# A change to a kernel

A Trainium2 kernel in Tile. Each change is traced through the code before it is run; then its result is given, and at the end why.

## The inputs

From the reference program:

~~~python
kernel_name = 'mk_adj_preln_d1_adj_512_d36d89'
def setup_inputs(seed: int = 0):
    np.random.seed(seed)
    _w = jnp.asarray
    def _rec_inputs():
        import jax
        import jax.numpy as jnp
        _gk = jax.random.key(seed)
        x = -0.0002928 + 1 * jax.random.normal(jax.random.fold_in(_gk, 1), (16, 1024, 512), jnp.float32)
        _w = (1.0 + jnp.arange(1024, dtype=jnp.float32)) ** -0.5
        _w = _w / _w.mean()
        _pij = jnp.clip(0.00390625 * _w[:, None] * _w[None, :], 0.0, 1.0)
        _a = jax.random.uniform(jax.random.fold_in(_gk, 2), (1024, 1024)) < _pij
        _a = jnp.logical_or(_a, jnp.eye(1024, dtype=bool))
        _af = _a.astype(jnp.float32)
        adj = _af
        return x, adj
    x, adj = _rec_inputs()
    def _L0_gnn_setup():
        import jax, jax.numpy as jnp
        import numpy as np
        B, N, D = (4, 2048, 512)
        H, HD = (8, 64)
        key = jax.random.key(seed)
        ks = jax.random.split(key, 6)
        x = jax.random.normal(ks[0], (B, N, D), dtype=jnp.float32)
        adj = (jax.random.uniform(ks[1], (N, N)) < 0.1).astype(jnp.float32)
        adj = jnp.maximum(adj, jnp.eye(N, dtype=jnp.float32))
        s = 0.02
        Wq = jax.random.normal(ks[2], (D, H * HD), dtype=jnp.float32) * s
        Wk = jax.random.normal(ks[3], (D, H * HD), dtype=jnp.float32) * s
        Wv = jax.random.normal(ks[4], (D, H * HD), dtype=jnp.float32) * s
        bq = jnp.zeros((H * HD,), dtype=jnp.float32)
        bk = jnp.zeros((H * HD,), dtype=jnp.float32)
        bv = jnp.zeros((H * HD,), dtype=jnp.float32)
        return {'x': x, 'adj': adj, 'Wq': Wq, 'bq': bq, 'Wk': Wk, 'bk': bk, 'Wv': Wv, 'bv': bv}
    _L0_gnn_all = _L0_gnn_setup()
    _L0_gnn_in = {k: v for k, v in _L0_gnn_all.items() if k in ('Wq', 'bq', 'Wk', 'bk', 'Wv', 'bv', )}
    del _L0_gnn_all
    return {
        "x": x,
        "adj": adj,
        "L0_gnn_Wq": _L0_gnn_in["Wq"],
        "L0_gnn_bq": _L0_gnn_in["bq"],
        "L0_gnn_Wk": _L0_gnn_in["Wk"],
        "L0_gnn_bk": _L0_gnn_in["bk"],
        "L0_gnn_Wv": _L0_gnn_in["Wv"],
        "L0_gnn_bv": _L0_gnn_in["bv"],
    }
~~~

## The kernel

This version passes the check below. Lines that stand in the diff are not repeated here, as marked.

~~~python
from contextlib import ExitStack
import concourse.bass as bass
import concourse.tile as tile
from concourse import mybir
from concourse.bass import ts
# ... lines 6 to 12 stand in the diff
AX = mybir.AxisListType
P = 128
H = 8
HD = 64
EPS = 1e-5
# ... lines 18 to 250 stand in the diff
    NT, NH, DC = N // P, N // 512, D // P
    TH = NT // NH
    with ExitStack() as ctx:
        pool = lambda name, bufs=1, **k: ctx.enter_context(tc.tile_pool(name=name, bufs=bufs, **k))
        const = pool("g_const")
        one = pool("g_one")
        work = pool("g_work", 2)
        ps = pool("g_ps", 2, space=bass.MemoryType.PSUM)
        ident = const.tile([P, P], F32, tag="ident", name="g_ident")
        make_identity(nc, ident)
        minus_half = const.tile([P, 1], F32, tag="mhalf", name="g_minus_half")
        nc.gpsimd.memset(minus_half, -0.5)
        W, bias = {}, {}
        for name, w, vec in (("k", Wk, bk), ("q", Wq, bq), ("v", Wv, bv)):
            W[name] = const.tile([P, DC, H * HD], F32, tag="w" + name, name="g_w" + name)
            nc.sync.dma_start(W[name], w.rearrange("(c p) n -> p c n", p=P))
            if name == "v":
                bias[name] = const.tile([P, H * HD], F32, tag="bv", name="g_bv_rows")
                src = bass.AP(tensor=vec.tensor, offset=vec.offset, ap=[[0, P], [1, H * HD]])
            else:
                bias[name] = const.tile([P, DC], F32, tag="b" + name, name=f"g_b{name}_cols")
                src = vec.rearrange("(c p) -> p c", p=P)
            nc.sync.dma_start(bias[name], src)
        mask = const.tile([P, NT, N], F32, tag="mask", name="g_mask")
        for t in range(NT):
            nc.sync.dma_start(mask[:, t, :], adj[ts(t, P), :])
            nc.vector.tensor_scalar(mask[:, t, :], mask[:, t, :], 0.0, BIG, op0=ALU.is_equal, op1=ALU.mult)
        with tc.For_i(0, B, 1) as b:
            X = one.tile([P, NT, D], F32, tag="x", name="g_x")
            nc.sync.dma_start(X, x[bass.ds(b, 1), :, :].rearrange("o (t p) d -> p (o t) d", p=P))
            HT = one.tile([P, DC, N], F32, tag="hT", name="g_hT")
            for t in range(NT):
                st = work.tile([P, nc.vector.BN_STATS_DIM], F32, tag="st", name=f"g_st_{t}")
                mv = work.tile([P, nc.vector.BN_AGGR_DIM], F32, tag="mv", name=f"g_mv_{t}")
                rstd = work.tile([P, 1], F32, tag="rstd", name=f"g_rstd_{t}")
                nc.vector.bn_stats(st, X[:, t, :])
                nc.vector.bn_aggr(mv, st)
                nc.vector.tensor_scalar_add(rstd, mv[:, 1:2], EPS)
                nc.gpsimd.tensor_tensor(rstd, rstd, minus_half, ALU.pow)
                hn = work.tile([P, D], F32, tag="hn", name=f"g_hn_{t}")
                nc.vector.tensor_scalar(hn, X[:, t, :], mv[:, 0:1], rstd, op0=ALU.subtract, op1=ALU.mult)
                pt = ps.tile([P, DC, P], F32, tag="a", name=f"g_pht_{t}")
                for c in range(DC):
                    nc.tensor.transpose(pt[:, c, :], hn[:, ts(c, P)], ident)
                nc.scalar.activation(HT[:, :, ts(t, P)], pt, AF.Relu)
            QT = one.tile([P, DC, N], F32, tag="qT", name="g_qT")
            KT = one.tile([P, DC, N], F32, tag="kT", name="g_kT")
            V = one.tile([P, NT, H * HD], F32, tag="v", name="g_v")
            for name, dst in (("q", QT), ("k", KT)):
                for p in range(DC):
                    for hf in range(NH):
                        acc = ps.tile([P, 512], F32, tag="a", name=f"g_p{name}_{p}_{hf}")
                        for c in range(DC):
                            nc.tensor.matmul(acc, W[name][:, c, ts(p, P)], HT[:, c, ts(hf, 512)], start=(c == 0), stop=(c == DC - 1))
                        d, bcol = dst[:, p, ts(hf, 512)], bias[name][:, p : p + 1]
                        if name == "q":
                            nc.vector.tensor_scalar(d, acc, bcol, -(HD**-0.5), op0=ALU.add, op1=ALU.mult)
                        else:
                            nc.scalar.activation(d, acc, AF.Identity, bias=bcol)
            for t in range(NT):
                acc = ps.tile([P, 512], F32, tag="a", name=f"g_pv_{t}")
                for c in range(DC):
                    nc.tensor.matmul(acc, HT[:, c, ts(t, P)], W["v"][:, c, :], start=(c == 0), stop=(c == DC - 1))
                nc.vector.tensor_add(V[:, t, :], acc, bias["v"])
            for it in range(NT):
                inv = work.tile([P, H], F32, tag="sum", name=f"g_sum_{it}")
                o = work.tile([P, D], F32, tag="o", name=f"g_o_{it}")
                for h in range(H):
                    p, rows = h // 2, slice((h % 2) * HD, (h % 2) * HD + HD)
                    sc = ps.tile([P, NH, 512], F32, tag="s", name=f"g_s_{it}_{h}", bufs=1)
                    for hf in range(NH):
                        nc.tensor.matmul(sc[:, hf, :], QT[rows, p, ts(it, P)], KT[rows, p, ts(hf, 512)], start=True, stop=True)
                    s = work.tile([P, N], F32, tag="S", name=f"g_S_{it}_{h}")
                    nmax = work.tile([P, 1], F32, tag="nmax", name=f"g_nmax_{it}_{h}")
                    nc.vector.tensor_tensor_reduce(
                        s, sc.rearrange("p a b -> p (a b)"), mask[:, it, :], 1.0, 3.0e38, ALU.add, ALU.min, nmax
                    )
                    nc.scalar.activation(s, s, AF.Exp, bias=nmax, scale=-1.0, accum_out=inv[:, h : h + 1])
                    pt = work.tile([P, NT, P], F32, tag="PT", name=f"g_PT_{it}_{h}")
                    for g in range(NT // 4):
                        pp = ps.tile([P, 4, P], F32, tag="a", name=f"g_pt_{it}_{h}_{g}")
                        for j in range(4):
                            nc.tensor.transpose(pp[:, j, :], s[:, ts(4 * g + j, P)], ident)
                        nc.vector.tensor_copy(pt[:, 4 * g : 4 * g + 4, :], pp)
                    po = ps.tile([P, HD], F32, tag="o", name=f"g_po_{it}_{h}")
                    for t in range(NT):
                        nc.tensor.matmul(po, pt[:, t, :], V[:, t, ts(h, HD)], start=(t == 0), stop=(t == NT - 1))
                    nc.vector.tensor_copy(o[:, ts(h, HD)], po)
                nc.vector.reciprocal(inv, inv)
                nc.vector.tensor_mul(
                    o.rearrange("p (h d) -> p h d", h=H),
                    o.rearrange("p (h d) -> p h d", h=H),
                    inv[:, :, None].to_broadcast([P, H, HD]),
# ... lines 344 to 364 stand in the diff
    ctx: ExitStack,
    tc: tile.TileContext,
    x: bass.AP,
    adj: bass.AP,
    Wq: bass.AP,
    bq: bass.AP,
    Wk: bass.AP,
    bk: bass.AP,
    Wv: bass.AP,
    bv: bass.AP,
    out: bass.AP,
# ... lines 376 to 386 stand in the diff
_INS = ["x", "adj", "L0_gnn_Wq", "L0_gnn_bq", "L0_gnn_Wk", "L0_gnn_bk", "L0_gnn_Wv", "L0_gnn_bv"]
_OUTS = [((16, 1024, 512), "float32")]
def kernel(**inputs):
    import numpy as _np
    import concourse.bacc as _bacc
    import concourse.tile as _tile
    from concourse import mybir as _mybir
    from concourse.bass_utils import run_bass_kernel_spmd as _run
    nc = _bacc.Bacc("TRN2", target_bir_lowering=False, num_devices=1)
    arrays, args = {}, []
    for name in _INS:
        a = _np.ascontiguousarray(inputs[name])
        arrays[f"in_{name}_dram"] = a
        args.append(nc.dram_tensor(f"in_{name}_dram", a.shape, _mybir.dt.from_np(a.dtype), kind="ExternalInput").ap())
    for i, (shape, dtype) in enumerate(_OUTS):
        dt = _mybir.dt.from_np(_np.dtype(dtype))
        args.append(nc.dram_tensor(f"out_{i}_dram", shape, dt, kind="ExternalOutput").ap())
    with _tile.TileContext(nc) as tc:
        gnn_attention_kernel(tc, *args)
    r = _run(nc, [arrays], core_ids=[0])
    got = tuple(r.results[0][f"out_{i}_dram"] for i in range(len(_OUTS)))
    return got[0]
~~~

## The check

Each version is built for the chip and then run in the instruction-level simulator with its race detector on. The run must end, and the outputs must be finite and agree with the reference within bounds. A version can fail by a data race, a semaphore race, a deadlock, NaN or inf, wrong values, a read of memory that it has not written, or a refusal by the build. The simulator fills memory that was never written with NaN and refuses most reads of bytes that still belong to an earlier tile. Tile gives a tile its slot at its first write; tiles of one tag take their slots in the order in which the code first writes them, while other ready work may be reordered; a deadlock over slots is found when the kernel is built. The race detector takes semaphore waits and drains, with what follows from them, as order. Queue order serves between TensorE's matmuls and transposes, except in the row-tile case below; on another engine it does not order a compute instruction's write after an earlier compute instruction's read, whatever the distance. It also counts as data races, when nothing orders them, two engines on one PSUM bank and 32-partition quadrant, reads included; two matmuls from different row tiles of one tiling mode into one bank and quadrant; and two Pool instructions in which different Q7 cores both read or both write the same 16 partitions, the cores being counted from each operand's start partition. A wait on an engine's compute instruction covers its earlier compute instructions. Most reads of SBUF or PSUM bytes last written under another tensor's name are refused, padding included.

## Change 1, to the kernel above

~~~diff
--- before.py
+++ after.py
@@ -6,7 +6,6 @@
 from concourse.masks import make_identity
 from concourse._compat import with_exitstack
 F32 = mybir.dt.float32
-BF16 = mybir.dt.bfloat16
 I32 = mybir.dt.int32
 AF = mybir.ActivationFunctionType
 ALU = mybir.AluOpType
@@ -18,233 +17,361 @@
 BIG = 1e9
 SUM_MAX = 2.0**40
 SUM_MIN = 2.0**-30
-def main_path(tc, x, adj, Wq, bq, Wk, bk, Wv, bv, out, sums):
+CAPS = (11, 8, 6, 5, 4, 4, 3, 2)
+PIECE = 5
+PIECES = 17
+LIST = CAPS[0] + PIECE * PIECES
+UNITS = ((0, 0, 6), (-1, 0, 5), (0, 6, 5), (1, 0, 4), (1, 4, 4), (2, 0, 6), (3, 0, 5), (4, 0, 4), (5, 0, 4), (6, 0, 3), (7, 0, 2))
+UMAX = max(n for _, _, n in UNITS)
+SLOTS = sum(n for _, _, n in UNITS)
+def main_path(tc, x, adj, Wq, bq, Wk, bk, Wv, bv, out, sums, cover):
     nc = tc.nc
     B, N, D = x.shape
     NT = N // P
-    NH = N // 512
-    TH = NT // NH
     DC = D // P
-    ITS = DC * NH
+    NU = len(UNITS)
+    x_rows = x.rearrange("b n d -> (b n) d")
+    out_rows = out.rearrange("b n d -> (b n) d")
+    on = bass.IndirectOffsetOnAxis
     with ExitStack() as ctx:
         pool = lambda name, bufs=1, **k: ctx.enter_context(tc.tile_pool(name=name, bufs=bufs, **k))
         const = pool("const")
-        xpool = pool("xpool", 4)
-        hpool = pool("hpool", 4)
-        kqpool = pool("kqpool", 2)
-        vpool = pool("vpool", 2)
-        ppool = pool("ppool", 12)
-        apool = pool("apool", 2)
+        xpool = pool("xpool", 14)
+        hpool = pool("hpool", 2)
+        htpool = pool("htpool", 12)
+        kvpool = pool("kvpool", 3)
+        gpool = pool("gpool", 3)
         work = pool("work", 2)
         small = pool("small", 4)
+        wpool = pool("wpool", 3)
+        dram = pool("dram", 3, space=bass.MemoryType.DRAM)
         psum = bass.MemoryType.PSUM
-        ps_s = pool("ps_s", 2, space=psum)
-        ps_o = pool("ps_o", 1, space=psum)
+        ps_h = pool("ps_h", 1, space=psum)
+        ps_kv = pool("ps_kv", 2, space=psum)
+        ps_q = pool("ps_q", 2, space=psum)
         ps_a = pool("ps_a", 2, space=psum)
-        X, HT, Q, K, V = {}, {}, {}, {}, {}
-        def load_x(b, t):
-            X[b, t] = xpool.tile([P, D], F32, tag="x", name=f"x_{b}_{t}")
-            nc.sync.dma_start(X[b, t], x[b, ts(t, P), :])
-        for t in range(2):
-            load_x(0, t)
+        ps_n = pool("ps_n", 1, space=psum)
+        def adj_tile(name):
+            return gpool.tile([P, 4, N], F32, tag="g", name=name)
+        adj_a = [adj_tile(f"adj_{g}") for g in range(NT // 4)]
+        for t in range(NT):
+            nc.sync.dma_start(adj_a[t // 4][:, t % 4, :], adj[ts(t, P), :])
         ident = const.tile([P, P], F32, tag="ident", name="ident")
         make_identity(nc, ident)
-        ones = const.tile([P, HD], F32, tag="ones", name="ones")
-        nc.gpsimd.memset(ones, 1.0)
         minus_half = const.tile([P, 1], F32, tag="mhalf", name="minus_half")
         nc.gpsimd.memset(minus_half, -0.5)
+        rows = gpool.tile([P, 5, N], F32, tag="g", name="rows")
+        iota, key_row, rank_row, from_end, junk = (rows[:, k, :] for k in range(5))
+        nc.gpsimd.iota(iota, pattern=[[1, N]], base=0, channel_multiplier=0, allow_small_or_imprecise_dtypes=True)
+        place = const.tile([P, NT], F32, tag="place", name="place")
+        nc.gpsimd.iota(place, pattern=[[P, NT]], base=0, channel_multiplier=1, allow_small_or_imprecise_dtypes=True)
+        below = const.tile([P, P], F32, tag="below", name="below")
+        nc.vector.tensor_scalar(below, iota[:, :P], place[:, 0:1], None, op0=ALU.is_gt)
         W = {}
         bias = {}
-        for name, w, vec in (("k", Wk, bk), ("q", Wq, bq), ("v", Wv, bv)):
+        for name, w, vec in (("k", Wk, bk), ("v", Wv, bv), ("q", Wq, bq)):
             W[name] = const.tile([P, DC, H * HD], F32, tag="w" + name, name="w" + name)
             nc.sync.dma_start(W[name], w.rearrange("(c p) n -> p c n", p=P))
-            if name == "v":
-                bias[name] = const.tile([P, H * HD], F32, tag="bv", name="bv_rows")
-                src = bass.AP(tensor=vec.tensor, offset=vec.offset, ap=[[0, P], [1, H * HD]])
-            else:
-                bias[name] = const.tile([P, DC], F32, tag="b" + name, name=f"b{name}_cols")
-                src = vec.rearrange("(c p) -> p c", p=P)
-            nc.sync.dma_start(bias[name], src)
-        mask = const.tile([P, NT, N], BF16, tag="mask", name="mask")
-        def make_mask(qt):
-            row = ppool.tile([P, N], F32, tag="p", name=f"adj_{qt}")
-            nc.sync.dma_start(row, adj[ts(qt, P), :])
-            nc.vector.tensor_scalar(row, row, 0.0, -BIG * HD**0.5, op0=ALU.is_equal, op1=ALU.mult)
-            for g in range(NT // 4):
-                pt = ps_a.tile([P, 4, P], F32, tag="acc", name=f"pmask_{qt}_{g}")
+            bias[name] = const.tile([P, H * HD], F32, tag="b" + name, name=f"b{name}_rows")
+            nc.sync.dma_start(bias[name], bass.AP(tensor=vec.tensor, offset=vec.offset, ap=[[0, P], [1, H * HD]]))
+        degree = const.tile([P, NT], F32, tag="degree", name="degree")
+        key = const.tile([P, NT], F32, tag="key", name="key")
+        rank = const.tile([P, NT], F32, tag="rank", name="rank")
+        perm_f = const.tile([P, NT], F32, tag="perm_f", name="perm_f")
+        perm = const.tile([P, NT], I32, tag="perm", name="perm")
+        for t in range(NT):
+            nc.vector.tensor_scalar(
+                junk, adj_a[t // 4][:, t % 4, :], 0.0, None, op0=ALU.not_equal, op1=ALU.add, accum_out=degree[:, t : t + 1]
+            )
+        nc.vector.scalar_tensor_tensor(key, degree, float(N), place, op0=ALU.mult, op1=ALU.subtract)
+        def as_row(row, col, name):
+            for half in range(2):
+                pt = ps_q.tile([P, 4, P], F32, tag="q", name=f"p_{name}_{half}")
                 for j in range(4):
-                    nc.tensor.transpose(pt[:, j, :], row[:, ts(4 * g + j, P)], ident)
-                nc.scalar.copy(mask[:, 4 * g : 4 * g + 4, ts(qt, P)], pt)
-        def norm(b, t):
+                    t = 4 * half + j
+                    nc.tensor.transpose(pt[:, j, :], col[:, t : t + 1].to_broadcast([P, P]), ident)
+                nc.scalar.copy(row[:, ts(half, 512)], pt.rearrange("p j q -> p (j q)"))
+        as_row(key_row, key, "key_row")
+        for t in range(NT):
+            nc.vector.tensor_scalar(
+                junk, key_row, key[:, t : t + 1], None, op0=ALU.is_gt, op1=ALU.add, accum_out=rank[:, t : t + 1]
+            )
+        as_row(rank_row, rank, "rank_row")
+        for t in range(NT):
+            nc.vector.scalar_tensor_tensor(
+                junk, rank_row, place[:, t : t + 1], iota, op0=ALU.is_equal, op1=ALU.mult, accum_out=perm_f[:, t : t + 1]
+            )
+            nc.vector.tensor_copy(perm[:, t : t + 1], perm_f[:, t : t + 1])
+        X, HN, HT, KV, ST = {}, {}, {}, {}, {}
+        def load_x(n):
+            b, t = divmod(n, NT)
+            X[n] = xpool.tile([P, D], F32, tag="x", name=f"x_{b}_{t}")
+            nc.gpsimd.indirect_dma_start(
+                out=X[n][:], out_offset=None, in_=x_rows, in_offset=on(ap=perm[:, t : t + 1], axis=0), element_offset=b * N * D
+            )
+        def stats(n):
+            b, t = divmod(n, NT)
             st = small.tile([P, nc.vector.BN_STATS_DIM], F32, tag="st", name=f"st_{b}_{t}")
             mv = small.tile([P, nc.vector.BN_AGGR_DIM], F32, tag="mv", name=f"mv_{b}_{t}")
             rstd = small.tile([P, 1], F32, tag="rstd", name=f"rstd_{b}_{t}")
-            shift = small.tile([P, 1], F32, tag="shift", name=f"shift_{b}_{t}")
-            nc.vector.bn_stats(st, X[b, t])
+            nc.vector.bn_stats(st, X[n])
             nc.vector.bn_aggr(mv, st)
             nc.vector.tensor_scalar_add(rstd, mv[:, 1:2], EPS)
             nc.gpsimd.tensor_tensor(rstd, rstd, minus_half, ALU.pow)
+            ST[n] = mv, rstd
+        def norm(n):
+            b, t = divmod(n, NT)
+            mv, rstd = ST.pop(n)
+            shift = small.tile([P, 1], F32, tag="shift", name=f"shift_{b}_{t}")
             nc.vector.scalar_tensor_tensor(shift, mv[:, 0:1], -1.0, rstd, op0=ALU.mult, op1=ALU.mult)
-            nc.scalar.activation(X[b, t], X[b, t], AF.Relu, bias=shift, scale=rstd)
-        def flip(b, t):
-            hf, tt = divmod(t, TH)
-            if tt == 0:
-                HT[b, hf] = hpool.tile([P, DC, 512], F32, tag="hT", name=f"hT_{b}_{hf}")
-            pt = ps_a.tile([P, DC, P], F32, tag="acc", name=f"pht_{b}_{t}")
-            hn = X.pop((b, t))
+            HN[n] = hpool.tile([P, D], F32, tag="h", name=f"h_{b}_{t}")
+            nc.scalar.activation(HN[n], X[n], AF.Relu, bias=shift, scale=rstd)
+        def flip(n):
+            b, t = divmod(n, NT)
+            hn = HN.pop(n)
+            pt = ps_h.tile([P, DC, P], F32, tag="pht", name=f"pht_{b}_{t}")
             for c in range(DC):
                 nc.tensor.transpose(pt[:, c, :], hn[:, ts(c, P)], ident)
-            nc.scalar.copy(HT[b, hf][:, :, ts(tt, P)], pt)
-        def proj_k(b, p, hf):
-            if hf == 0:
-                K[b, p] = kqpool.tile([P, N], F32, tag="k", name=f"kT_{b}_{p}")
-            acc = ps_a.tile([P, 512], F32, tag="acc", name=f"pk_{b}_{p}_{hf}")
+            HT[n] = htpool.tile([P, DC, P], F32, tag="hT", name=f"hT_{b}_{t}")
+            nc.scalar.copy(HT[n], pt)
+        def project(pt, name, n):
             for c in range(DC):
-                nc.tensor.matmul(acc, W["k"][:, c, ts(p, P)], HT[b, hf][:, c, :], start=(c == 0), stop=(c == DC - 1))
-            nc.scalar.activation(K[b, p][:, ts(hf, 512)], acc, AF.Identity, bias=bias["k"][:, p : p + 1])
-        def proj_q(b, p, hf):
-            Q[b, p, hf] = kqpool.tile([P, 512], F32, tag="q", name=f"qT_{b}_{p}_{hf}", bufs=3)
-            acc = ps_a.tile([P, 512], F32, tag="acc", name=f"pq_{b}_{p}_{hf}")
-            for c in range(DC):
-                nc.tensor.matmul(acc, W["q"][:, c, ts(p, P)], HT[b, hf][:, c, :], start=(c == 0), stop=(c == DC - 1))
-            nc.vector.tensor_scalar(Q[b, p, hf], acc, bias["q"][:, p : p + 1], None, op0=ALU.add)
-        def proj_v(b, t):
+                nc.tensor.matmul(pt, HT[n][:, c, :], W[name][:, c, :], start=(c == 0), stop=(c == DC - 1))
+        def proj_kv(n):
+            b, t = divmod(n, NT)
             if t == 0:
-                V[b] = vpool.tile([P, NT, H * HD], F32, tag="v", name=f"v_{b}")
-            hf, tt = divmod(t, TH)
-            acc = ps_a.tile([P, 512], F32, tag="acc", name=f"pv_{b}_{t}")
-            for c in range(DC):
-                nc.tensor.matmul(acc, HT[b, hf][:, c, ts(tt, P)], W["v"][:, c, :], start=(c == 0), stop=(c == DC - 1))
-            nc.vector.tensor_add(V[b][:, t, :], acc, bias["v"])
-        PR, ACC, OT, RS, XR = {}, {}, {}, {}, {}
-        def where(i):
-            b, j = divmod(i, ITS)
-            return b, j // NH, j % NH
-        def scores(i, kt):
-            b, p, qh = where(i)
-            ps = ps_s.tile([P, 2, 512], F32, tag="s", name=f"ps_{i}_{kt}")
-            for r in range(2):
-                rows = slice(r * HD, r * HD + HD)
-                nc.tensor.matmul(ps[:, r, :], K[b, p][rows, ts(kt, P)], Q[b, p, qh][rows, :], start=True, stop=True)
-            pr = PR[i, kt] = ppool.tile([P, 2, 512], F32, tag="p", name=f"p_{i}_{kt}")
-            m = mask[:, kt, ts(qh, 512)]
-            nc.vector.tensor_tensor(pr, ps, m[:, None, :].to_broadcast([P, 2, 512]), ALU.add)
-            nc.scalar.activation(pr, pr, AF.Exp, scale=HD**-0.5)
-            if kt == 1:
-                ACC[i] = apool.tile([P, 2, 512], F32, tag="a", name=f"a_{i}")
-                nc.gpsimd.tensor_tensor(ACC[i], PR[i, 0], pr, ALU.add)
-            elif kt > 1:
-                nc.gpsimd.tensor_tensor(ACC[i], ACC[i], pr, ALU.add)
-        def weighted_sum(i):
-            b, p, qh = where(i)
-            po = ps_o.tile([P, 512], F32, tag="o", name=f"po_{i}")
-            for kt in range(NT):
-                pr = PR.pop((i, kt))
-                for r in range(2):
-                    rows = slice(r * HD, r * HD + HD)
-                    nc.tensor.matmul(
-                        po[rows, :],
-                        V[b][:, kt, p * P + r * HD : p * P + r * HD + HD],
-                        pr[:, r, :],
-                        start=(kt == 0),
-                        stop=(kt == NT - 1),
-                    )
-            pr_sum = ps_o.tile([P, 512], F32, tag="r", name=f"pr_{i}")
-            acc = ACC.pop(i)
-            for r in range(2):
-                rows = slice(r * HD, r * HD + HD)
-                nc.tensor.matmul(pr_sum[rows, :], ones, acc[:, r, :], start=True, stop=True)
-            OT[i] = work.tile([P, 512], F32, tag="ot", name=f"ot_{i}")
-            nc.scalar.copy(OT[i], po)
-            RS[i] = work.tile([P, 512], F32, tag="rs", name=f"rs_{i}")
-            nc.scalar.copy(RS[i], pr_sum)
-            XR[i] = work.tile([P, TH, P], F32, tag="xr", name=f"xr_{i}")
-            nc.sync.dma_start(XR[i], rows_of(x, i))
-        def rows_of(a, i):
-            b, p, qh = where(i)
-            return a[b, ts(qh, 512), ts(p, P)].rearrange("(t q) d -> q t d", q=P)
-        def finish(i):
-            pt = ps_a.tile([P, TH, P], F32, tag="acc", name=f"prt_{i}")
-            rs = RS.pop(i)
-            for t in range(TH):
-                nc.tensor.transpose(pt[:, t, :], rs[:, ts(t, P)], ident)
-            s = sums[:, i, :]
-            nc.vector.tensor_scalar(s.rearrange("q (t r) -> q t r", r=2), pt[:, :, 0:P:HD], 2.0**-60, None, op0=ALU.max)
-            inv = small.tile([P, 2 * TH], F32, tag="inv", name=f"inv_{i}")
+                KV[b] = dram.tile([N, 2 * D], F32, tag="kv", name=f"kv_{b}")
+            kv = kvpool.tile([P, 2, D], F32, tag="kvt", name=f"kvt_{b}_{t}")
+            for j, name in enumerate("kv"):
+                pt = ps_kv.tile([P, D], F32, tag="pkv", name=f"p{name}_{b}_{t}")
+                project(pt, name, n)
+                nc.vector.tensor_tensor(kv[:, j, :], pt, bias[name], ALU.add)
+            nc.sync.dma_start(KV[b][ts(t, P), :], kv.rearrange("p j d -> p (j d)"))
+        spot = const.tile([P, SLOTS], F32, tag="spot", name="spot")
+        index = const.tile([P, SLOTS], I32, tag="index", name="index")
+        mask = const.tile([P, SLOTS], F32, tag="mask", name="mask")
+        first_col = {}
+        col = 0
+        for tile_, first, count in UNITS:
+            first_col[tile_, first] = col
+            col += count
+        owner = const.tile([P, P], F32, tag="owner", name="owner")
+        owner_t = const.tile([P, P], F32, tag="owner_t", name="owner_t")
+        def spread(t, found):
+            for tile_, first, count in UNITS:
+                if tile_ == t:
+                    c = first_col[t, first]
+                    nc.vector.tensor_copy(spot[:, c : c + count], found[:, first : first + count])
+        def make_lists():
+            nc.vector.tensor_scalar(from_end, rank_row, -1.0, float(N), op0=ALU.mult, op1=ALU.add)
+            adj_p = [adj_tile(f"adj_sorted_{g}") for g in range(NT // 4)]
+            for t in range(NT):
+                row = adj_p[t // 4][:, t % 4, :]
+                nc.gpsimd.indirect_dma_start(out=row, out_offset=None, in_=adj, in_offset=on(ap=perm[:, t : t + 1], axis=0))
+                nc.vector.scalar_tensor_tensor(row, row, 0.0, from_end, op0=ALU.not_equal, op1=ALU.mult)
+                if t:
+                    found = small.tile([P, 8], F32, tag="found", name=f"found_{t}")
+                    nc.vector.max(found, row)
+                    spread(t, found)
+            row = adj_p[0][:, 0, :]
+            found = const.tile([P, LIST + 1], F32, tag="found0", name="found_0")
+            for k in range(LIST // 8):
+                nc.vector.max(found[:, ts(k, 8)], row)
+                if k < LIST // 8 - 1:
+                    nc.vector.match_replace(row, found[:, ts(k, 8)], row, 0.0)
+            spread(0, found)
+            rest = found[:, CAPS[0] : LIST]
+            flag = small.tile([P, PIECES], F32, tag="flag", name="flag")
+            count = small.tile([P, 1], F32, tag="count", name="count")
+            nc.vector.tensor_scalar(
+                flag, rest.rearrange("p (c k) -> p c k", k=PIECE)[:, :, 0], 0.0, None, op0=ALU.is_gt, op1=ALU.add, accum_out=count
+            )
+            before = ps_n.tile([P, 1], F32, tag="n", name="p_before")
+            nc.tensor.matmul(before, below, count, start=True, stop=True)
+            begin = found[:, LIST : LIST + 1]
+            nc.vector.tensor_copy(begin, before)
+            end = small.tile([P, 1], F32, tag="end", name="end")
+            nc.vector.tensor_tensor(end, begin, count, ALU.add)
+            nc.vector.tensor_scalar(owner, iota[:, :P], end, None, op0=ALU.is_lt)
+            nc.vector.scalar_tensor_tensor(owner, iota[:, :P], begin, owner, op0=ALU.is_ge, op1=ALU.mult)
+            p_ot = ps_h.tile([P, P], F32, tag="pht", name="p_owner_t")
+            nc.tensor.transpose(p_ot, owner, ident)
+            nc.scalar.copy(owner_t, p_ot)
+            width = LIST + 1 - CAPS[0]
+            p_list = ps_n.tile([P, width], F32, tag="n", name="p_list")
+            nc.tensor.matmul(p_list, owner, found[:, CAPS[0] : LIST + 1], start=True, stop=True)
+            part = small.tile([P, 1], F32, tag="part", name="part")
+            nc.vector.tensor_tensor(part, place[:, 0:1], p_list[:, width - 1 : width], ALU.subtract)
+            pick = small.tile([P, PIECES], F32, tag="pick", name="pick")
+            nc.vector.tensor_scalar(pick, iota[:, :PIECES], part, None, op0=ALU.is_equal)
+            picked = small.tile([P, PIECES, PIECE], F32, tag="picked", name="picked")
+            nc.vector.tensor_tensor(
+                picked,
+                p_list[:, : PIECES * PIECE].rearrange("p (c k) -> p c k", k=PIECE),
+                pick[:, :, None].to_broadcast([P, PIECES, PIECE]),
+                ALU.mult,
+            )
+            c = first_col[-1, 0]
+            nc.vector.tensor_reduce(spot[:, c : c + PIECE], picked.rearrange("p c k -> p k c"), AX.X, ALU.add)
+            at = small.tile([P, SLOTS], F32, tag="at", name="at")
+            nc.vector.tensor_scalar(at, spot, -1.0, float(N), op0=ALU.mult, op1=ALU.add)
+            nc.vector.tensor_scalar(index, at, float(N - 1), None, op0=ALU.min)
+            nc.vector.tensor_scalar(mask, spot, 0.0, -BIG * HD**0.5, op0=ALU.is_equal, op1=ALU.mult)
+            used = small.tile([P, SLOTS], F32, tag="used", name="used")
+            nc.vector.tensor_scalar(used, spot, 0.0, None, op0=ALU.is_gt, op1=ALU.add, accum_out=cover[:, 0:1])
+            nc.vector.tensor_reduce(cover[:, 1:2], degree, AX.X, ALU.add)
+        Q, G, WT, ACC = {}, {}, {}, {}
+        def queries(b, t):
+            pt = ps_q.tile([P, D], F32, tag="q", name=f"pq_{b}_{t}")
+            if t >= 0:
+                project(pt, "q", b * NT + t)
+                HT.pop(b * NT + t)
+            else:
+                nc.tensor.matmul(pt, owner, Q[b, 0], start=True, stop=True)
+                Q[b, t] = pt
+                return
+            if t == 0:
+                q = Q[b, t] = work.tile([P, D], F32, tag="q0", name=f"q0_{b}")
+            else:
+                q = Q[b, t] = pt
+            nc.vector.tensor_tensor(q, pt, bias["q"], ALU.add)
+        def gather(i):
+            b, u = divmod(i, NU)
+            t, first, count = UNITS[u]
+            c = first_col[t, first]
+            G[i] = gpool.tile([P, UMAX, 2, D], F32, tag="g", name=f"g_{b}_{u}")
+            for s in range(count):
+                nc.gpsimd.indirect_dma_start(
+                    out=G[i][:, s].rearrange("p j d -> p (j d)"),
+                    out_offset=None,
+                    in_=KV[b][:],
+                    in_offset=on(ap=index[:, c + s : c + s + 1], axis=0),
+                )
+        def score(i):
+            b, u = divmod(i, NU)
+            t, first, count = UNITS[u]
+            c = first_col[t, first]
+            k = G[i][:, :count, 0, :]
+            nc.vector.tensor_tensor(k, k, Q[b, t][:, None, :].to_broadcast([P, count, D]), ALU.mult)
+            if first == 0:
+                WT[b, t] = wpool.tile([P, CAPS[t] if t >= 0 else PIECE, H], F32, tag="w" if t else "w0", name=f"w_{b}_{t}")
+            w = WT[b, t][:, first : first + count, :]
+            nc.vector.tensor_reduce(w, k.rearrange("p s (h d) -> p s h d", h=H), AX.X, ALU.add)
+            nc.vector.tensor_tensor(w, w, mask[:, c : c + count, None].to_broadcast([P, count, H]), ALU.add)
+            nc.scalar.activation(w, w, AF.Exp, scale=HD**-0.5)
+        ON_ACT = ()
+        def weigh(i):
+            b, u = divmod(i, NU)
+            t, first, count = UNITS[u]
+            v = G[i][:, :count, 1, :].rearrange("p s (h d) -> p s h d", h=H)
+            w = WT[b, t][:, first : first + count, :]
+            if u in ON_ACT:
+                for s in range(count):
+                    for h in range(H):
+                        nc.scalar.mul(v[:, s, h, :], v[:, s, h, :], w[:, s, h : h + 1])
+            else:
+                nc.vector.tensor_tensor(v, v, w[:, :, :, None].to_broadcast([P, count, H, HD]), ALU.mult)
+        BY_REDUCE = (1,)
+        def add_up(i):
+            b, u = divmod(i, NU)
+            t, first, count = UNITS[u]
+            v = G.pop(i)[:, :count, 1, :]
+            home = max(t, 0)
+            units = [k for k, (t_, _, _) in enumerate(UNITS) if max(t_, 0) == home]
+            if u == units[0]:
+                ACC[b, home] = ps_a.tile([P, D], F32, tag="acc", name=f"acc_{b}_{home}")
+            acc = ACC[b, home]
+            if u in BY_REDUCE:
+                r = work.tile([P, D], F32, tag="r", name=f"r_{b}_{u}")
+                nc.vector.tensor_reduce(r, v.rearrange("p s d -> p d s"), AX.X, ALU.add)
+                terms = [r]
+            else:
+                terms = [v[:, s, :] for s in range(count)]
+            for k, term in enumerate(terms):
+                nc.tensor.matmul(
+                    acc,
+                    owner_t if t < 0 else ident,
+                    term,
+                    start=(u == units[0] and k == 0),
+                    stop=(u == units[-1] and k == len(terms) - 1),
+                )
+        def finish(b, t):
+            s = sums[:, b * NT + t, :]
+            nc.vector.tensor_reduce(s, WT.pop((b, t)).rearrange("p s h -> p h s"), AX.X, ALU.add)
+            if t == 0:
+                more = small.tile([P, H], F32, tag="more", name=f"more_{b}")
+                nc.vector.tensor_reduce(more, WT.pop((b, -1)).rearrange("p s h -> p h s"), AX.X, ALU.add)
+                pt = ps_n.tile([P, H], F32, tag="n", name=f"p_more_{b}")
+                nc.tensor.matmul(pt, owner_t, more, start=True, stop=True)
+                nc.vector.tensor_tensor(s, s, pt, ALU.add)
+            inv = small.tile([P, H], F32, tag="inv", name=f"inv_{b}_{t}")
             nc.vector.reciprocal(inv, s)
-            pt = ps_a.tile([P, TH, P], F32, tag="acc", name=f"pot_{i}")
-            ot = OT.pop(i)
-            for t in range(TH):
-                nc.tensor.transpose(pt[:, t, :], ot[:, ts(t, P)], ident)
-            o = work.tile([P, TH, P], F32, tag="o", name=f"o_{i}")
+            o = work.tile([P, D], F32, tag="o", name=f"o_{b}_{t}")
             nc.vector.tensor_mul(
-                o.rearrange("q t (r d) -> q (t r) d", r=2),
-                pt.rearrange("q t (r d) -> q (t r) d", r=2),
-                inv[:, :, None].to_broadcast([P, 2 * TH, HD]),
-            )
-            nc.gpsimd.tensor_tensor(o, o, XR.pop(i), ALU.add)
-            nc.sync.dma_start(rows_of(out, i), o)
-        def fillers(i):
-            b, p, qh = where(i)
-            j = i % ITS
-            nb, np_ = (b, p + 1) if p + 1 < DC else (b + 1, 0)
-            groups = []
-            if qh == 0:
-                groups.append((proj_q, b, p, 1))
-                if nb < B:
-                    groups += [(proj_k, nb, np_, 0), (proj_k, nb, np_, 1)]
-            else:
-                if nb < B:
-                    groups.append((proj_q, nb, np_, 0))
-                if b + 1 < B:
-                    groups += [(proj_v, b + 1, j - 1), (proj_v, b + 1, j)]
-            out = [[], [], [], []]
-            for place, g in zip((0, 2, 3), groups):
-                out[place].append(g)
-            if i:
-                out[1].append((weighted_sum, i - 1))
-                out[2].append((finish, i - 1))
-            flips = {0: (0, 1), 1: (2,), 2: (3,), 3: (4,), 4: (5,), 5: (6, 7)}
-            if b + 1 < B:
-                for n, t in enumerate(flips.get(j, ())):
-                    out[0 if n == 0 else 3].insert(0, (flip, b + 1, t))
-                for t in ((2, 3), (4,), (5,), (6,), (7,), ())[j] if j < 6 else ():
-                    out[1].append((load_norm, b + 1, t))
-            if j == 6 and b + 2 < B:
-                out[1] += [(load_norm, b + 2, 0)]
-            if j == 7 and b + 2 < B:
-                out[1] += [(load_norm, b + 2, 1)]
-            return out
-        def load_norm(b, t):
-            load_x(b, t)
-            norm(b, t)
-        for t in range(NT):
-            if t >= 2:
-                load_x(0, t)
-            norm(0, t)
-            flip(0, t)
-        for t in range(TH):
-            make_mask(t)
-        proj_k(0, 0, 0)
-        proj_k(0, 0, 1)
-        proj_q(0, 0, 0)
-        for t in range(TH, NT):
-            make_mask(t)
-        for t in range(NT):
-            proj_v(0, t)
-        if B > 1:
-            load_norm(1, 0)
-            load_norm(1, 1)
-        total = B * ITS
-        for i in range(total):
-            fill = fillers(i)
-            for quarter in range(4):
-                scores(i, 2 * quarter)
-                scores(i, 2 * quarter + 1)
-                for f, *a in fill[quarter]:
-                    f(*a)
-        weighted_sum(total - 1)
-        finish(total - 1)
+                o.rearrange("p (h d) -> p h d", h=H),
+                ACC.pop((b, t)).rearrange("p (h d) -> p h d", h=H),
+                inv[:, :, None].to_broadcast([P, H, HD]),
+            )
+            nc.gpsimd.tensor_tensor(o, o, X.pop(b * NT + t), ALU.add)
+            nc.gpsimd.indirect_dma_start(
+                out=out_rows, out_offset=on(ap=perm[:, t : t + 1], axis=0), in_=o[:], in_offset=None, element_offset=b * N * D
+            )
+        tiles = B * NT
+        done = [0]
+        def ahead(n):
+            if n + 4 < tiles:
+                load_x(n + 4)
+            if n + 2 < tiles:
+                stats(n + 2)
+            if n + 1 < tiles:
+                flip(n + 1)
+            proj_kv(n)
+            if n + 2 < tiles:
+                norm(n + 2)
+        def go_ahead(target):
+            while done[0] < min(tiles, target):
+                ahead(done[0])
+                done[0] += 1
+        for n in range(min(4, tiles)):
+            load_x(n)
+        for n in range(min(2, tiles)):
+            stats(n)
+            norm(n)
+        flip(0)
+        make_lists()
+        LEAD = 2
+        with tc.manual_schedule(engines={mybir.EngineType.PE, mybir.EngineType.DVE, mybir.EngineType.Activation, mybir.EngineType.Pool}):
+            go_ahead(NT + LEAD)
+            total = B * NU
+            gather(0)
+            gather(1)
+            queries(0, 0)
+            passed = 0
+            for i in range(total):
+                b, u = divmod(i, NU)
+                if u == 0:
+                    passed = 0
+                passed += UNITS[u][2]
+                if i + 2 < total:
+                    gather(i + 2)
+                score(i)
+                if i:
+                    weigh(i - 1)
+                go_ahead(NT * (b + 1) + LEAD + NT * passed // SLOTS)
+                if i + 1 < total:
+                    nb, nu = divmod(i + 1, NU)
+                    nt = UNITS[nu][0]
+                    if (nb, nt) not in Q:
+                        queries(nb, nt)
+                if i:
+                    add_up(i - 1)
+                    pb, pu = divmod(i - 1, NU)
+                    home = max(UNITS[pu][0], 0)
+                    if pu == NU - 1 or max(UNITS[pu + 1][0], 0) != home:
+                        finish(pb, home)
+            weigh(total - 1)
+            add_up(total - 1)
+            finish(B - 1, NT - 1)
 def general_path(tc, x, adj, Wq, bq, Wk, bk, Wv, bv, out):
     nc = tc.nc
     B, N, D = x.shape
@@ -344,21 +471,25 @@
                 )
                 nc.vector.tensor_add(o, o, X[:, it, :])
                 nc.sync.dma_start(out[bass.ds(b, 1), ts(it, P), :].rearrange("o p d -> p (o d)"), o)
-def all_rows_fine(tc, pool, sums, count):
+def all_rows_fine(tc, pool, sums, cover, count):
     nc = tc.nc
     flat = sums.rearrange("p i s -> p (i s)")
-    both = pool.tile([P, 2], F32, tag="c_both", name="c_both")
+    both = pool.tile([P, 4], F32, tag="c_both", name="c_both")
     nc.vector.tensor_reduce(both[:, 0:1], flat, AX.X, ALU.add)
     nc.vector.tensor_reduce(both[:, 1:2], flat, AX.X, ALU.min)
     nc.vector.tensor_scalar(both[:, 0:1], both[:, 0:1], SUM_MAX, None, op0=ALU.is_lt)
     nc.vector.tensor_scalar(both[:, 1:2], both[:, 1:2], SUM_MIN, None, op0=ALU.is_gt)
+    nc.vector.tensor_copy(both[:, 2:4], cover)
     ones = pool.tile([P, 1], F32, tag="c_ones", name="c_ones")
     nc.gpsimd.memset(ones, 1.0)
     with tc.tile_pool(name="c_ps", bufs=1, space=bass.MemoryType.PSUM) as ps:
-        n = ps.tile([1, 2], F32, tag="n", name="c_n")
+        n = ps.tile([1, 4], F32, tag="n", name="c_n")
         nc.tensor.matmul(n, ones, both, start=True, stop=True)
+        got = pool.tile([1, 4], F32, tag="c_got", name="c_got")
+        nc.vector.tensor_copy(got, n)
+        nc.vector.tensor_tensor(got[:, 2:3], got[:, 2:3], got[:, 3:4], ALU.subtract)
         total = pool.tile([1, 1], F32, tag="c_total", name="c_total")
-        nc.vector.tensor_reduce(total, n, AX.X, ALU.add)
+        nc.vector.tensor_reduce(total, got[:, 0:3], AX.X, ALU.add)
         nc.vector.tensor_scalar(count, total, 2.0 * P, None, op0=ALU.is_equal)
 @with_exitstack
 def gnn_attention_kernel(
@@ -376,11 +507,12 @@
 ):
     B, N, D = x.shape
     keep = ctx.enter_context(tc.tile_pool(name="keep", bufs=1))
-    sums = keep.tile([P, B * (D // P) * (N // 512), 2 * (512 // P)], F32, tag="sums", name="sums")
-    main_path(tc, x, adj, Wq, bq, Wk, bk, Wv, bv, out, sums)
+    sums = keep.tile([P, B * (N // P), H], F32, tag="sums", name="sums")
+    cover = keep.tile([P, 2], F32, tag="cover", name="cover")
+    main_path(tc, x, adj, Wq, bq, Wk, bk, Wv, bv, out, sums, cover)
     fine = keep.tile([1, 1], I32, tag="fine", name="fine")
     with tc.tile_pool(name="c_sb", bufs=1) as pool:
-        all_rows_fine(tc, pool, sums, fine)
+        all_rows_fine(tc, pool, sums, cover, fine)
     ok = tc.nc.values_load(fine, min_val=0, max_val=1)
     with tc.If(ok == 0):
         general_path(tc, x, adj, Wq, bq, Wk, bk, Wv, bv, out)
~~~

### Trace

1. Hunks in order.
- Header: `BF16` goes.
- Constants: `CAPS`, `PIECE`, `PIECES`, `LIST`, `UNITS`, `UMAX`, `SLOTS`.
- `main_path` is rewritten. Rows are sorted by degree through `perm`; `X` arrives by indirect DMA (`xpool` 14); `HN` has 2 slots, `HT` 12; K and V go to DRAM tiles `KV`; tag "g" has 3 slots shared by adjacency, `rows`, sorted adjacency and `G`; PSUM pools are `ps_h`, `ps_kv`, `ps_q`, `ps_a`, `ps_n`; the main loop stands under `tc.manual_schedule`, which names PE, DVE, Activation and Pool.
- `all_rows_fine`: `both` grows to 4 columns, with `cover` and `got`.
- Entry: `sums` is [P, 128, 8], `cover` is new.

2. Constants. `CAPS` sums to 43; with 5 for the extra unit that is 48. The running sum of `UNITS` is 6, 11, 16, 20, 24, 30, 35, 39, 43, 46, 48, so `SLOTS` = 48 and `UMAX` = 6. `LIST` = 11 + 85 = 96, which is 12 rounds of 8. Every slice of `found` fits its 97 columns.

3. PSUM: 1 + 2 + 2 + 2 + 1 = 8 banks, every tile at most 2 KiB. It fits exactly.

4. SBUF bytes per partition: const about 34,000; x 28,672; h 4,096; hT 24,576; kvt 12,288; g 3 × 24,576 = 73,728; work 12,288; small about 5,000; wpool about 1,900; keep about 4,200. The sum is about 200,700 against about 212,800. The margin is near 12 KiB, so space is no fault.

5. Operand legality. `score` multiplies an SBUF `k` by `Q[b, t]`, which is PSUM for t != 0: one PSUM input. `queries` adds in place on fp32 PSUM with an SBUF bias, which is legal by the Trainium skill's PSUM page (one PSUM tensor input, 4-byte writes). Pool instructions touch only `rstd`, `minus_half`, `o`, `X`, `iota` and DMAs: no PSUM. `queries(b, -1)` takes `Q[b, 0]` as moving operand, and that one is the SBUF tile "q0".

6. Setup values. `key` = degree × 1024 − place stays at most 2^20, exact in fp32 and distinct, so `rank` is a permutation and `perm` its inverse. `spot` holds N − rank; `index` = min(N − spot, N − 1) stays in 0..1023 for empty slots too, and `mask` suppresses those. The columns of `spot` are covered by `spread` for tiles 0..7 and by the reduce for unit −1, so all 48 are written before `at` reads them.

7. Tag "g" in setup. The first three tiles are `adj_0`, `adj_1` and `rows`. The two sorted tiles reuse the slots of the original adjacency after the degree loop. `G[0]`, `G[1]` and `G[2]` then follow once the sorted tiles and `rows` have had their last readers in `make_lists`. None of those readers waits on a gather. It closes.

8. Tag "g" in the loop. At trip i, `gather(i + 2)` needs the slot of `G[i - 1]`, whose last reader is `add_up(i - 1)` later in the same trip, on PE. Can PE reach it while Pool stands at the gather? `weigh(i - 1)` is ahead of `go_ahead` on DVE. PE first does `flip(n + 1)`, whose `HN` comes from `norm` in the previous `ahead`. With two `ahead` calls in one trip, the second flip would need a `pow` queued behind the gather. Targets add `NT * passed // SLOTS` = 1, 1, 2, 3, 4, 5, 5, 6, 7, 7, 8, then 1 past that at the next batch. No trip steps by two. The `shift` on DVE waits for that `pow`, but the two evacuations of `proj_kv` precede it. This cycle does not exist.

9. `HT`, 12 slots. At u = 4 of batch 0 the target is 14, so `flip(14)` needs the slot of `HT[2]`, which `queries(0, 2)` reads only after `go_ahead`. Is this a cycle? The first write of `HT[14]` is the ScalarE copy; the transposes go to `ps_h`. PE goes on through `proj_kv(13)`, which reads `HT[13]`, to `queries(0, 2)` without waiting for that copy. The pq slot it takes was that of `Q[0, -1]`, read at u = 1. It resolves. At u = 5 the same holds with `HT[3]`.

10. `X`, 14 slots. First write: `nc.gpsimd.indirect_dma_start(out=X[n][:], ...)`, on Pool. Last read: `nc.gpsimd.tensor_tensor(o, o, X.pop(b * NT + t), ALU.add)` in `finish`, also on Pool. Counting: the opening loop loads X 0..3. `go_ahead(NT + LEAD)` = `go_ahead(10)` runs `ahead(0)` to `ahead(9)`, each with `load_x(n + 4)`, giving X 4..13. Fourteen tiles are then live and none has been through `finish`.

11. Trip i = 0: `passed` = 6, target = 8 + 2 + 48 // 48 = 11, `done` is 10, so `ahead(10)` runs and 14 < 128 gives `load_x(14)`. This fifteenth tile needs the slot of `X[0]`. Could `X[0]` be free sooner? `norm` writes to `HN` and does not end its life; the residual add in `finish(0, 0)` still reads it. `finish(0, 0)` is called when units 0, 1 and 2 of home 0 have been added up, that is at i = 3 (`pu` = 2, unit 3 has home 1).

12. Is there a way round? Pool is in the engine set of `tc.manual_schedule`, so its instructions keep code order: `gather(2)`, `load_x(14)`, the `pow` of stats(12), `gather(3)`, ..., the residual add of `finish(0, 0)`. `load_x(14)` waits for an instruction behind it on its own queue. Independently, `finish(0, 0)` needs `add_up(2)`, whose `G[2]` is gathered earlier, but the Pool add itself remains behind the stuck load. Unlike step 9, writer and releasing reader share one engine. A free scheduler could defer `load_x(14)` past the add; the named engine set removes that freedom.

13. Later trips ask for more: at u = 4 of batch 0, `load_x(17)` stands before `finish(0, 1)`, with only X 0 finished, so 17 slots would be wanted against 14. The count of step 11 is not an edge artefact. `kvpool`, `ps_kv`, `ps_h` and `hpool` have their releasing reads earlier in code order or on the free sync queue.

14. `all_rows_fine`: `got` columns 0 and 1 sum to 256 when both range tests pass, and column 2 is the covered count minus the degree total, 0 when all neighbours are covered. It closes, as does `cover`, whose two columns are written in `make_lists`.

15. Weighing. Space, banks, indices and operands close. The slot cycle on tag "x" at `load_x(14)` is met on every schedule that keeps Pool in code order, and it would be found when the kernel is built. The remaining doubt is how strictly `manual_schedule` holds indirect DMAs issued from Pool, since its body is not printed. The forecast is a deadlock over the `xpool` slots.

Verdict before the run: it deadlocks (chance of passing: 27 in 100).

### Result

The version deadlocked.

~~~text
DeadlockException: Deadlock detected!
Tile x_1_6_790 (needed by I-793, InstDMACopy from kernel.py::109) is waiting for a slot of tag 'x' of pool 'xpool' (bufs=14); all of that tag's slots are held by x_0_0_206, x_0_1_210, x_0_2_214, x_0_3_218, x_0_4_365, x_0_5_402, x_0_6_438, x_0_7_474, x_1_0_510, x_1_1_546, x_1_2_582, x_1_3_618, x_1_4_654, x_1_5_691.
If the tiles on a line above must be live at the same time, raise bufs= for their tag or give some of them another tag.
  line 536, in kernel: with _tile.TileContext(nc) as tc:
~~~

## Trying a fix

Steps 11 and 12 found it: `x_1_6` is `X[14]`, and `x_0_0` to `x_1_5` hold the 14 slots. Demand peaks at u = 5: nineteen loaded per batch offset, one finished, so 18. `gather(i + 2)` likewise precedes the `BY_REDUCE` read it awaits; issuing it after `go_ahead` cures that.

~~~diff
--- before.py
+++ after.py
@@ -37,5 +37,5 @@
         pool = lambda name, bufs=1, **k: ctx.enter_context(tc.tile_pool(name=name, bufs=bufs, **k))
         const = pool("const")
-        xpool = pool("xpool", 14)
+        xpool = pool("xpool", 18)
         hpool = pool("hpool", 2)
         htpool = pool("htpool", 12)
@@ -353,10 +353,10 @@
                     passed = 0
                 passed += UNITS[u][2]
-                if i + 2 < total:
-                    gather(i + 2)
                 score(i)
                 if i:
                     weigh(i - 1)
                 go_ahead(NT * (b + 1) + LEAD + NT * passed // SLOTS)
+                if i + 2 < total:
+                    gather(i + 2)
                 if i + 1 < total:
                     nb, nu = divmod(i + 1, NU)
~~~

Eighteen slots meet the peak. They add 8,192 bytes per partition, about 208,800 in all against about 212,800. At i = 2 the old order closed a second cycle: `gather(4)`, the `pow` behind it, `shift`, then the reduce of `G[1]` on DVE; the move puts `pow` first. The 13 wanted `HT` tiles still rest on step 9. The narrow space and unexercised values leave doubt. Chance of passing: 73 in 100.

The patched version passed the check.

The pass confirms that 18 slots and the later gather build and compute correctly together in the check; the patched version was not run on a chip. The patch cures the slot fault for the check. It gives up 8,192 bytes per partition and the place of `gather(i + 2)` in the code ahead of `score(i)` and `go_ahead`. No run tested either hunk alone, so the need for the move rests on the code. Dropping unit 1 from `BY_REDUCE` was another place for the second cycle, not for the first. The moved gather still stands in the code ahead of the `BY_REDUCE` read; what ends that cycle is that the `pow`, which the read waits for through `shift`, now stands ahead of the gather on Pool.

## Why change 1 failed

The read that frees a slot must not wait for the load that needs the slot, whether through data or through an order that an engine keeps; the rule comes from the message and the code. Here `load_x(14)` stands on Pool ahead of the residual add that frees `X[0]`. Before the change `flip` popped `X`, the residual came through its own `XR` tile, and no `tc.manual_schedule` fixed the order. The same rule covers `gather(i + 2)` and the reduce at u = 1, a cycle found by the printed code and not run.

On a chip. The build stops while the instructions are being ordered, so no program exists and nothing reaches a chip.

The trace in hindsight. Step 8 is false where it puts the last reader of `G[i - 1]` on PE for every unit: for u = 1, in `BY_REDUCE`, `add_up` reads `v` with a `tensor_reduce` on DVE, behind `shift`, so the cycle that the step denies does exist there. No build reached that second cycle, since the first fault stopped the failing version and the patched version has the gather moved. Steps 10 to 12 decided the case. The list in step 5 of what Pool touches leaves out, among others, `place` and the `ones` of `all_rows_fine`, neither of which is in PSUM. The result does not settle the doubt of step 15 about Pool's indirect DMAs. DVE is named in the engine set too, and `stats(14)`, which reads `X[14]`, stands at i = 3 before the DVE work of `finish(0, 0)`, so DVE order alone would close the cycle. The pass agrees with the closure of step 9 for `HT`, whose 12 slots were left as they are; for "g" in the loop it tests only the moved gather.

To carry over. When a manually ordered kernel prefetches into a pool, count the tiles loaded before each tile's last read, trip by trip, against `bufs`. Where the count is over, check whether that read waits for the load that needs the slot: because the load stands on its engine ahead of the read or of work that the read waits for, or because work that uses the loaded tile stands ahead of them on another engine.
